# A change to a kernel

A Trainium2 kernel in raw Bass. Each change is traced through the code before it is run; then its result is given, and at the end why.

## The inputs

From the reference program:

~~~python
kernel_name = 'mk_gnn_resnorm_d2_gnn_r32_482ac2'
~~~

The reference program's inputs, by name, type and shape:

~~~text
x: float32 [3125, 16]
src: int32 [103125]
dst: int32 [103125]
edge_attr_3: float32 [103125, 3]
edge_attr_48: float32 [103125, 48]
edge_type_8: int32 [103125]
L0_gnn_fc0_w1: float32 [48, 48]
L0_gnn_fc0_b1: float32 [48]
L0_gnn_fc0_w2: float32 [48, 320]
L0_gnn_fc0_b2: float32 [320]
L0_gnn_fc1_w1: float32 [48, 48]
L0_gnn_fc1_b1: float32 [48]
L0_gnn_fc1_w2: float32 [48, 320]
L0_gnn_fc1_b2: float32 [320]
L0_gnn_bn0_gs: float32 [16]
L0_gnn_bn0_bs: float32 [16]
L0_gnn_bn0_gv: float32 [4]
L0_gnn_bn1_gs: float32 [16]
L0_gnn_bn1_bs: float32 [16]
L1_gnn_W1: float32 [8, 16, 32]
L1_gnn_root1: float32 [16, 32]
L1_gnn_b1: float32 [32]
L1_gnn_W2: float32 [8, 32, 16]
L1_gnn_root2: float32 [32, 16]
L1_gnn_b2: float32 [16]
~~~

## The kernel

This version passes the check below. Parts that the changes do not touch are left out, as marked.

~~~python
import concourse.bass as bass
from concourse import mybir
from contextlib import ExitStack
NODES, EDGES = 3125, 103125
NS, NV, NREL, HID = 16, 4, 8, 32
FD = 3 * NS
EPS = 1e-5
P = 128
TILE_G = 4
GROUP = TILE_G * P
STEPS = -(-EDGES // (2 * GROUP))
GROUPS = 2 * STEPS
TILES = GROUPS * TILE_G
LO4, LO8, LO16 = 784, 392, 196
NPAD = 4 * LO4
CH = 98
C4, C8, C16 = LO4 // CH, LO8 // CH, LO16 // CH
NQ = NPAD // CH
Y1_EACH = 2 * C8
F1 = NS + 3 * NV + 1
M1 = 4 * F1
FT = NS + 3 * NV + NREL
RT = NV + FT
NW1 = (NS + NV) * NS
H1AT = 64
HROWS = FD + 1
PADS = NPAD - NODES
LOW_ACT = 3
assert STEPS * 2 * GROUP >= EDGES and NODES < NPAD and PADS <= CH
K_IOTA, K_H29, K_H32, K_H16, K_END = 0, LO4, LO4 + M1, LO4 + M1 + P, LO4 + M1 + 2 * P
Q_ID, Q_CNT, Q_SUM, Q_SQ, Q_B0, Q_B1, Q_S16 = 0, P, P + M1, P + 2 * M1, P + 3 * M1, 2 * P + 3 * M1, 3 * P + 3 * M1
Q_PAD4 = 4 * P + 3 * M1
Q_ISS, Q_PAD8, Q_END = Q_PAD4 + 1, Q_PAD4 + 2, Q_PAD4 + 3
def gnn_kernel(nc, x, dst, src, typ, attr, vec, w1, fcb, w2a, w2b, bn0, bn1, rw1, rr1, rb1, rw2, rr2, rb2,
               cst16, cst32, out):
    f32, bf16, f16, i32 = mybir.dt.float32, mybir.dt.bfloat16, mybir.dt.float16, mybir.dt.int32
    ALU, ACT, AX = mybir.AluOpType, mybir.ActivationFunctionType, mybir.AxisListType.X
    ds = bass.ds
    hid_d = nc.dram_tensor("hid_d", (GROUPS, HROWS, GROUP), f32, kind="Internal").ap()
    row_d = nc.dram_tensor("row_d", (NPAD, FT), f32, kind="Internal").ap()
    cidx_d = nc.dram_tensor("cidx_d", (P, TILES), i32, kind="Internal").ap()
    y1_d = nc.dram_tensor("y1_d", (NPAD * NREL, HID), f32, kind="Internal").ap()
    y2_d = nc.dram_tensor("y2_d", (NPAD * NREL, NS), f32, kind="Internal").ap()
    ctx = ExitStack()
    with ctx:
        def sb(name, shape, dt=f32):
            return ctx.enter_context(nc.sbuf_tensor(name, shape, dt))
        def sem(name):
            return ctx.enter_context(nc.semaphore(name))
        def sems(name):
            return [sem(f"{name}{b}") for b in range(2)]
        k16, k32 = sb("k16", [P, K_END], f16), sb("k32", [P, Q_END])
        w1_s, fcb_s = sb("w1_s", [P, H1AT + HROWS]), sb("fcb_s", [H1AT + HROWS, 1])
        w2a_s, w2b_s = sb("w2a_s", [H1AT + HROWS, NW1]), sb("w2b_s", [H1AT + HROWS, NW1])
        bn0_s, bn1_s = sb("bn0_s", [M1, 2]), sb("bn1_s", [P, 2])
        rb1_s, rb2_s = sb("rb1_s", [P, 1]), sb("rb2_s", [P, 1])
        rw1_s = sb("rw1_s", [P, 8, NREL * HID])
        rr1_s = sb("rr1_s", [P, 2, 4, HID])
        rw2_s = sb("rw2_s", [P, 4, NREL * NS])
        rr2_s = sb("rr2_s", [P, 2, 8, NS])
        src_i, dst_i, typ_i = sb("src_i", [P, TILES], i32), sb("dst_i", [P, TILES], i32), sb("typ_i", [P, TILES], i32)
        cidx_i = sb("cidx_i", [P, TILES], i32)
        typ_f = sb("typ_f", [P, TILES])
        s_hi4, s_lo4, s_hi8, s_lo8 = (sb(n, [P, TILES]) for n in ("s_hi4", "s_lo4", "s_hi8", "s_lo8"))
        d_hi4, d_lo4, d_hi8, d_lo8 = (sb(n, [P, TILES]) for n in ("d_hi4", "d_lo4", "d_hi8", "d_lo8"))
        d_lo16, d_seg, bit = sb("d_lo16", [P, TILES]), sb("d_seg", [P, TILES]), sb("bit", [P, TILES])
        early = sb("early", [P, TILES * NREL // 2])
        vec_s = early[:, 0:3 * TILES].rearrange("p (t c) -> p t c", c=3)
        tsel = early[:, :].bitcast(bf16).rearrange("p (t r) -> p t r", r=NREL)
        sh = sb("sh", [P, TILES, 3])
        norm = sb("norm", [P, TILES])
        we = sb("we", [P, TILES])
        ix = [sb(f"ix{b}", [P, TILE_G], i32) for b in range(2)]
        attr_s = [sb(f"attr{b}", [P, GROUP]) for b in range(2)]
        hid = [sb(f"hid{b}", [H1AT + HROWS, GROUP]) for b in range(2)]
        rows = [sb(f"rows{b}", [P, TILE_G * RT]) for b in range(2)]
        low = [sb(f"low{b}", [P, TILE_G, LO4], bf16) for b in range(2)]
        high = [sb(f"high{b}", [P, TILE_G * P], bf16) for b in range(2)]
        dist = sb("dist", [P, TILE_G * P], bf16)
        ldist = sb("ldist", [P, LOW_ACT, LO8], bf16)
        ddist = sb("ddist", [P, TILE_G, LO16], bf16)
        dlow = [sb(f"dlow{b}", [P, TILE_G, LO16], bf16) for b in range(2)]
        dseg = [sb(f"dseg{b}", [P, TILE_G, P], bf16) for b in range(2)]
        stk = [sb(f"stk{b}", [P, 3, TILE_G * P], bf16) for b in range(2)]
        prod = sb("prod", [P, 2, 2 * NW1])
        msg = [sb(f"msg{b}", [P, TILE_G * (NV + F1)]) for b in range(2)]
        part = sb("part", [P, 3, TILE_G * HID], bf16)
# ... lines 88 to 97 left out
        xr = sb("xr", [CH, C8, 8 * NS])
        x1 = sb("x1", [CH, C8, 8 * NS])
        x2 = sb("x2", [CH, C8, 8 * NS])
        x1t = sb("x1t", [P, LO8])
        ht = sb("ht", [P, LO4])
        ysb = sb("ysb", [CH, C8 * 8 * NREL * HID])
        lnm, lnv, lnr = sb("lnm", [CH, NQ]), sb("lnv", [CH, NQ]), sb("lnr", [CH, NQ])
        lnd = sb("lnd", [CH, NQ, NS])
        PS = ctx.enter_context(nc.psum_tensor("PS", [P, 8, 512], f32))
        ACC, CNT, HP, WP = 0, 2, 3, 4
        s_small, s_edge, s_x = sem("small_loaded"), sem("edge_arrays_loaded"), sem("x_rows_loaded")
        s_blk, s_zero = sem("block_weights_loaded"), sem("cleared")
        s_ix = [sems(f"index_loaded{n}_") for n in range(4)]
        s_gat = [sems(f"rows_gathered{n}_") for n in range(4)]
        s_in = [sems(f"net_input_loaded{n}_") for n in range(2)]
        s_hid, s_relu, s_hst = sem("hidden_made"), sem("hidden_rectified"), sems("hidden_stored")
        s_w = [sem(f"weights_made{n}") for n in range(2)]
        s_prod = [sem(f"products_made{n}") for n in range(2)]
        s_red = [sem(f"messages_made{n}") for n in range(4)]
        s_cast0 = [sem(f"first_part_cut{n}") for n in range(4)]
        s_cast1 = [sem(f"second_part_cut{n}") for n in range(4)]
        s_sub = [sem(f"rest_left{n}") for n in range(4)]
        s_mask = [sem(f"hi_onehot{n}") for n in range(4)]
# ... lines 121 to 128 left out
        s_clear, s_dif, s_hold = sem("operands_cleared"), [sem(f"distances_made{n}") for n in range(4)], sem("scalar_may_go")
        def k(col, n, rows_=P):
            return k32[0:rows_, col:col + n]
        HIGH = [(M1, K_H29, s_hi4), (P, K_H16, s_hi8), (P, K_H32, d_hi4), (P, K_H16, d_hi8)]
        LOW = [(s_lo4, LO4), (s_lo8, LO8), (d_lo4, LO4), (d_lo8, LO8)]
        MESSAGE = [F1, NS, HID, NS]
        REDUCTIONS = [3, 1, 1, 1]
        def message(n, b):
            f, before = MESSAGE[n], NV if n == 0 else 0
            return msg[b][:, 0:TILE_G * (before + f)].rearrange("p (t f) -> p t f", f=before + f)[:, :, before:]
        def parts(n, m):
            return part[:, m, 0:TILE_G * MESSAGE[n]].rearrange("p (t f) -> p t f", f=MESSAGE[n])
        def rests(n):
            return rest[:, 0:TILE_G * MESSAGE[n]].rearrange("p (t f) -> p t f", f=MESSAGE[n])
        def groups(eng, step):
            step(0, 0)
            step(1, 1)
            with eng.Fori(1, STEPS) as i:
                step(2 * i, 0)
                step(2 * i + 1, 1)
        def pipelined(eng, step):
            step(0, 0)
            step(1, 1)
            with eng.Fori(1, STEPS - 1) as i:
                step(2 * i, 0)
                step(2 * i + 1, 1)
            step(GROUPS - 2, 0)
            step(GROUPS - 1, 1)
        def first(g, n=2):
            return isinstance(g, int) and g < n
        def last_group(g):
            return isinstance(g, int) and g == GROUPS - 1
        def turn(g, b):
            return g // 2 + 1 if isinstance(g, int) else (g - b) // 2 + 1
        block = ctx.enter_context(nc.Block())
        @block.sync
        def _(eng):
            eng.dma_start(vec_s, vec).then_inc(s_edge, 16)
            for t, s in ((typ_i, typ), (src_i, src), (dst_i, dst)):
                eng.dma_start(t[:, :], s).then_inc(s_edge, 16)
            eng.wait_ge(s_clear, 1)
            for t, s in ((k16, cst16), (w1_s[0:FD], w1), (fcb_s, fcb), (w2a_s[0:HROWS], w2a),
                         (w2b_s[H1AT:H1AT + HROWS], w2b)):
                eng.dma_start(t[:, :], s).then_inc(s_small, 16)
            def load_late():
                for t, s in ((k32, cst32), (bn0_s, bn0), (bn1_s, bn1), (rb1_s, rb1), (rb2_s, rb2)):
                    eng.dma_start(t[:, :], s).then_inc(s_late, 16)
                xv = x.rearrange("(h c p) f -> c p h f", c=C8, p=CH)
                for c in range(C8):
                    eng.dma_start(xr[:, c, :].rearrange("p (h f) -> p h f", h=8), xv[c]).then_inc(s_x, 16)
                eng.wait_ge(s_zero, 1)
                for h in range(8):
                    eng.dma_start(rw1_s[h * NS:(h + 1) * NS, h, :], rw1).then_inc(s_blk, 16)
                    eng.dma_start(rr1_s[h * NS:(h + 1) * NS, h % 2, h // 2, :], rr1).then_inc(s_blk, 16)
                    eng.dma_start(rr2_s[(h // 2) * HID:(h // 2 + 1) * HID, h % 2, h, :], rr2).then_inc(s_blk, 16)
                for h in range(4):
                    eng.dma_start(rw2_s[h * HID:(h + 1) * HID, h, :], rw2).then_inc(s_blk, 16)
            def load_ix(n, g, b, idx):
                if not first(g):
                    eng.wait_ge(s_gat[n][b], (turn(g, b) - 1) * (16 * TILE_G))
                at = ds(g * TILE_G, TILE_G) if not isinstance(g, int) else slice(g * TILE_G, (g + 1) * TILE_G)
                eng.dma_start(ix[b][:, :], idx[:, at]).then_inc(s_ix[n][b], 16)
            def pass1(g, b):
                load_ix(0, g, b, dst)
                if not first(g):
                    eng.wait_ge(s_hid, g - 1)
                at = ds(g * GROUP, GROUP) if not isinstance(g, int) else slice(g * GROUP, (g + 1) * GROUP)
                eng.dma_start(attr_s[b][0:FD, :], attr[:, at]).then_inc(s_in[0][b], 16)
            groups(eng, pass1)
            load_late()
# ... lines 199 to 201 left out
            def pass2(g, b):
                load_ix(1, g, b, dst)
                if not first(g):
                    eng.wait_ge(s_w[1], 2 * (g - 1))
                at = ds(g, 1) if not isinstance(g, int) else slice(g, g + 1)
                eng.dma_start(hid[b][H1AT:H1AT + HROWS, :], hid_d[at, :, :].rearrange("a k n -> k (a n)")).then_inc(s_in[1][b], 16)
            eng.wait_ge(s_w[0], 2 * GROUPS)
            groups(eng, pass2)
            eng.wait_ge(s_pre, 1)
            eng.dma_start(cidx_d, cidx_i[:, :]).then_inc(s_cidx, 16)
            eng.wait_ge(s_cidx, 16)
            for b in range(2):
                eng.wait_ge(s_gat[1][b], 16 * TILE_G * STEPS)
            yd = y1_d.rearrange("(h c p r) f -> c p h (r f)", h=8, c=C8, p=CH)
            for c in range(C8):
                eng.wait_ge(s_ysb, 2 * (c + 1))
                eng.wait_ge(s_yact, 2 * (c + 1))
                eng.dma_start(yd[c], ysb[:, c * 8 * NREL * HID:(c + 1) * 8 * NREL * HID]
                              .rearrange("p (h r) -> p h r", h=8)).then_inc(s_tab, 16)
            groups(eng, lambda g, b: load_ix(2, g, b, cidx_d))
            for b in range(2):
                eng.wait_ge(s_gat[2][b], 16 * TILE_G * STEPS)
            yd = y2_d.rearrange("(h c p r) f -> c p h (r f)", h=4, c=C4, p=CH)
            for c in range(C4):
                even, odd = Y1_EACH + c // 2 + 1, Y1_EACH + (c + 1) // 2
                eng.wait_ge(s_ysb, even)
                eng.wait_ge(s_yact, odd)
                eng.dma_start(yd[c], ysb[:, c * 512:(c + 1) * 512].rearrange("p (h r) -> p h r", h=4))\
                   .then_inc(s_tab, 16)
            groups(eng, lambda g, b: load_ix(3, g, b, cidx_d))
            eng.wait_ge(s_node, NODE_OUT)
            ov = out.rearrange("(h c p) f -> c p h f", c=C8, p=CH)
            for c in range(C8):
                eng.dma_start(ov[c], x2[:, c, :].rearrange("p (h f) -> p h f", h=8)).then_inc(s_out, 16)
            eng.wait_ge(s_out, 16 * C8)
        @block.gpsimd
        def _(eng):
            for t in (w1_s, w2a_s, w2b_s, attr_s[0], attr_s[1]):
                last = eng.memset(t[:, :], 0.0)
            last.then_inc(s_clear, 1)
            for t in (rw1_s, rw2_s):
                eng.memset(t[:, :, :], 0.0)
            for t in (rr1_s, rr2_s):
                last = eng.memset(t[:, :, :, :], 0.0)
            last.then_inc(s_zero, 1)
            eng.wait_ge(s_zero, 1)
            def gather(n, g, b, table, width, used, room=0):
                eng.wait_ge(s_ix[n][b], 16 * turn(g, b))
                if not first(g):
                    used(g)
                eng.sem_inc(s_go, 1)
                for u in range(TILE_G):
                    eng.indirect_dma_start(rows[b][:, u * (width + room) + room:(u + 1) * (width + room)], None, table,
                                           bass.IndirectOffsetOnAxis(ix[b][:, u:u + 1], 0)).then_inc(s_gat[n][b], 16)
            groups(eng, lambda g, b: gather(0, g, b, x, NS, lambda g: eng.wait_ge(s_prod[0], 2 * (g - 1))))
            eng.wait_ge(s_prod[0], 2 * GROUPS)
            eng.wait_ge(s_tab, 16)
            groups(eng, lambda g, b: gather(1, g, b, row_d, FT, lambda g: eng.wait_ge(s_prod[1], 2 * (g - 1)), NV))
            eng.wait_ge(s_prod[1], 2 * GROUPS)
            eng.wait_ge(s_tab, 16 * (1 + C8))
            groups(eng, lambda g, b: gather(2, g, b, y1_d, HID, lambda g: eng.wait_ge(s_red[2], g - 1)))
            eng.wait_ge(s_red[2], GROUPS)
            eng.wait_ge(s_tab, 16 * (1 + C8 + C4))
            groups(eng, lambda g, b: gather(3, g, b, y2_d, NS, lambda g: eng.wait_ge(s_red[3], g - 1)))
        @block.tensor
        def _(eng):
            mm = nc.tensor.matmul
            eng.wait_ge(s_small, 80)
            def scatter(n, g, b, cols, lo, halves):
                eng.wait_ge(s_stk[n], g + 1)
                for u in range(TILE_G):
                    for part_ in range(3):
                        for half in range(halves):
                            last = mm(PS[0:cols, ACC + half, 0:LO8], stk[b][:, part_, u * cols:(u + 1) * cols],
                                      low[b][:, u, half * LO8:(half + 1) * LO8], start=False, stop=True,
                                      skip_group_check=True)
                    if n == 0:
                        last = mm(PS[:, CNT, 0:LO16], dseg[b][:, u, :], dlow[b][:, u, :], start=False, stop=True,
                                  skip_group_check=True)
                last.then_inc(s_scat[n], 1)
            def make_hidden(g, b):
                eng.wait_ge(s_in[0][b], 16 * turn(g, b))
                if not (isinstance(g, int) and g == 0):
                    eng.wait_ge(s_relu, g)
                mm(PS[0:H1AT + HROWS, HP, :], w1_s[:, :], attr_s[b][:, :], start=True, stop=True).then_inc(s_hid, 1)
            def make_weights(n, g, w2, ready):
                b_ready, b = ready
                b_ready()
                for h in range(2):
                    if not (isinstance(g, int) and g == 0):
                        eng.wait_ge(s_prod[n], 2 * g - 1 + h)
                    for u in range(2):
                        last = mm(PS[:, WP + 2 * h + u, 0:NW1], hid[b][:, (2 * h + u) * P:(2 * h + u + 1) * P],
                                  w2[:, :], start=True, stop=True)
                    last.then_inc(s_w[n], 1)
            def step1(g, b):
                make_weights(0, g, w2a_s, (lambda: eng.wait_ge(s_relu, g + 1), b))
                if not last_group(g):
                    make_hidden(g + 1, 1 - b)
                if not first(g):
                    scatter(0, g - 2, b, M1, LO4, 2)
            eng.wait_ge(s_node, 1)
            for half in range(2):
                mm(PS[:, ACC + half, 0:LO8], zeros[:, 0:P], zeros[:, 0:LO8], start=True, stop=True, skip_group_check=True)
            mm(PS[:, CNT, 0:LO16], zeros[:, 0:P], zeros[:, 0:LO16], start=True, stop=True, skip_group_check=True)\
                .then_inc(s_scat[0], 1)
            make_hidden(0, 0)
            pipelined(eng, step1)
            for g in (GROUPS - 2, GROUPS - 1):
                scatter(0, g, g % 2, M1, LO4, 2)
            pe = [0]
            def done(ins):
                pe[0] += 1
                ins.then_inc(s_pe, 1)
# ... lines 316 to 336 left out
            eng.wait_ge(s_node, NODE_ROWS1)
            mm(PS[:, ACC, 0:LO8], zeros[:, 0:P], zeros[:, 0:LO8], start=True, stop=True, skip_group_check=True)\
                .then_inc(s_scat[1], 1)
            def step2(g, b):
                make_weights(1, g, w2b_s, (lambda: eng.wait_ge(s_in[1][b], 16 * turn(g, b)), b))
                if not first(g):
                    scatter(1, g - 2, b, P, LO8, 1)
            groups(eng, step2)
            for g in (GROUPS - 2, GROUPS - 1):
                scatter(1, g, g % 2, P, LO8, 1)
            eng.wait_ge(s_node, NODE_SUM2)
# ... lines 348 to 379 left out
            def scatter4(g, b):
                eng.wait_ge(s_stk[3], g + 1)
                for u in range(TILE_G):
                    for part_ in range(3):
                        last = mm(PS[:, 2, 0:LO8], stk[b][:, part_, u * P:(u + 1) * P], low[b][:, u, 0:LO8],
                                  start=False, stop=True, skip_group_check=True)
                last.then_inc(s_scat[3], 1)
# ... lines 387 to 393 left out
        def _(eng):
            act = nc.scalar.activation
            shf = sh[:, :, :].rearrange("p t c -> p (t c)")
            eng.wait_ge(s_edge, 64)
            act(shf, early[:, 0:3 * TILES], ACT.Square).then_inc(s_rt, 1)
            eng.wait_ge(s_sqrt, 2)
            act(norm[:, :], norm[:, :], ACT.Sqrt).then_inc(s_rt, 1)
            eng.wait_ge(s_small, 80)
            def tile(g, u):
                return ds(g * TILE_G + u, 1) if not isinstance(g, int) else slice(g * TILE_G + u, g * TILE_G + u + 1)
            def distances(n, g):
                cols, kcol, hi = HIGH[n]
                if not first(g, 1):
                    eng.wait_ge(s_mask[n], g)
                eng.sem_inc(s_hold, 1)
                for u in range(TILE_G):
                    last = act(dist[:, u * cols:(u + 1) * cols], k16[:, kcol:kcol + cols], ACT.Abs,
                               bias=hi[:, tile(g, u)], scale=-1.0)
                    if n == 0:
                        last = act(ddist[:, u, :], k16[:, K_IOTA:K_IOTA + LO16], ACT.Abs,
                                   bias=d_lo16[:, tile(g, u)], scale=-1.0)
                    if n == 1 and u < LOW_ACT:
                        last = act(ldist[:, u, :], k16[:, K_IOTA:K_IOTA + LO8], ACT.Abs,
                                   bias=s_lo8[:, tile(g, u)], scale=-1.0)
                last.then_inc(s_dif[n], 1)
            def masks(n, g, b):
                cols = HIGH[n][0]
                if not first(g):
                    eng.wait_ge(s_scat[n], g)
                eng.wait_ge(s_dif[n], g + 1)
                if n == 0:
                    act(dlow[b][:, :, :], ddist[:, :, :], ACT.Relu, bias=1.0, scale=-1.0)
                if n == 1:
                    act(low[b][:, 0:LOW_ACT, 0:LO8], ldist[:, :, :], ACT.Relu, bias=1.0, scale=-1.0)
                act(high[b][:, 0:TILE_G * cols], dist[:, 0:TILE_G * cols], ACT.Relu, bias=1.0, scale=-1.0)\
                    .then_inc(s_mask[n], 1)
            def casts(n, g, b):
                w = TILE_G * MESSAGE[n]
                eng.wait_ge(s_red[n], (g + 1) * REDUCTIONS[n])
                if not first(g, 1):
                    eng.wait_ge(s_stk[n], g)
                act(parts(n, 0), message(n, b), ACT.Copy).then_inc(s_cast0[n], 1)
                eng.wait_ge(s_sub[n], 2 * g + 1)
                act(part[:, 1, 0:w], rest[:, 0:w], ACT.Copy).then_inc(s_cast1[n], 1)
            def behind(n, g, b):
                if not first(g, 1):
                    casts(n, g - 1, 1 - b)
                    masks(n, g - 1, 1 - b)
            def finish(n):
                casts(n, GROUPS - 1, 1)
                masks(n, GROUPS - 1, 1)
            eng.wait_ge(s_edge_made, 1)
            act(shf, shf, ACT.Copy, scale=3.0 ** 0.5).then_inc(s_rt, 1)
            def rectify(g, b):
                eng.wait_ge(s_hid, g + 1)
                if not first(g):
                    eng.wait_ge(s_w[0], 2 * (g - 1))
                    eng.wait_ge(s_hst[b], 16 * (turn(g, b) - 1))
                act(hid[b][:, :], PS[0:H1AT + HROWS, HP, :], ACT.Relu, bias=fcb_s[:, 0:1]).then_inc(s_relu, 1)
            def store_hidden(g, b):
                eng.wait_ge(s_relu, g + 1)
                at = ds(g, 1) if not isinstance(g, int) else slice(g, g + 1)
                eng.dma_start(hid_d[at, :, :].rearrange("a k n -> k (a n)"), hid[b][H1AT:H1AT + HROWS, :])\
                   .then_inc(s_hst[b], 16)
            def pass1(g, b):
                behind(0, g, b)
                if not last_group(g):
                    rectify(g + 1, 1 - b)
                distances(0, g)
                if not last_group(g):
                    store_hidden(g + 1, 1 - b)
            rectify(0, 0)
            store_hidden(0, 0)
            pipelined(eng, pass1)
            finish(0)
            def root(n, value):
                eng.wait_ge(s_node, value)
                act(st[0:n, 3:4], st[0:n, 3:4], ACT.Sqrt).then_inc(s_act, 1)
            root(M1, NODE_VAR1)
            act(shf, shf, ACT.Copy, scale=3.0 ** -0.5).then_inc(s_rt, 1)
            eng.wait_ge(s_node, NODE_ROWS1)
            eng.dma_start(row_d.rearrange("(q p) f -> p q f", p=CH), r2[:, :, :]).then_inc(s_tab, 16)
            def pass2(g, b):
                behind(1, g, b)
                distances(1, g)
# ... lines 479 to 481 left out
            root(P, NODE_VAR2)
            eng.wait_ge(s_node, NODE_LN1)
            act(lnr[:, :], lnv[:, :], ACT.Sqrt).then_inc(s_act, 1)
            y1v = ysb[:, :].rearrange("p (n m) -> p n m", m=512)
            def odd_rows(count, before):
                for n in range(1, count, 2):
                    eng.wait_ge(s_pe, before + n + 1)
                    act(y1v[:, n, :], PS[0:CH, 4 + n % 4, :], ACT.Copy).then_inc(s_yact, 1)
            odd_rows(4 * C8, 9)
            def relational(n):
                def step(g, b):
                    behind(n, g, b)
                    distances(n, g)
                pipelined(eng, step)
                finish(n)
            relational(2)
            eng.wait_ge(s_scat[2], 1 + GROUPS)
            for half in range(2):
                last = act(ht[:, half * LO8:(half + 1) * LO8], PS[:, ACC + half, 0:LO8], ACT.Relu, bias=rb1_s[:, 0:1])
            last.then_inc(s_act, 1)
            eng.wait_ge(s_tab, 16 * (1 + C8))
            odd_rows(C4, 9 + 4 * C8)
            relational(3)
            eng.wait_ge(s_node, NODE_LN2)
            act(lnr[:, :], lnv[:, :], ACT.Sqrt).then_inc(s_act, 1)
            eng.wait_ge(s_tab, 16 * (1 + C8 + C4))
        @block.vector
        def _(eng):
            v = nc.vector
            node = [0]
            def link(ins):
                node[0] += 1
                ins.then_inc(s_node, 1)
                eng.wait_ge(s_node, node[0])
            def at(name, value):
                assert node[0] == value, (name, node[0])
# ... lines 518 to 523 left out
            def step(ins):
                chain[0] += 1
                ins.then_inc(s_sqrt, 1)
                eng.wait_ge(s_sqrt, chain[0])
# ... lines 528 to 530 left out
            def split4(i, hi4, lo4):
                step(v.tensor_copy(lo4[:, :], i[:, :]))
                step(v.tensor_scalar(hi4[:, :], lo4[:, :], float(LO4), None, ALU.is_ge))
                for m in (2, 3):
                    step(v.scalar_tensor_tensor(hi4[:, :], lo4[:, :], float(m * LO4), hi4[:, :], ALU.is_ge, ALU.add))
                step(v.scalar_tensor_tensor(lo4[:, :], hi4[:, :], -float(LO4), lo4[:, :], ALU.mult, ALU.add))
            def split8(hi4, lo4, hi8, lo8):
                step(v.tensor_scalar(bit[:, :], lo4[:, :], float(LO8), None, ALU.is_ge))
                step(v.scalar_tensor_tensor(hi8[:, :], hi4[:, :], 2.0, bit[:, :], ALU.mult, ALU.add))
                step(v.scalar_tensor_tensor(lo8[:, :], bit[:, :], -float(LO8), lo4[:, :], ALU.mult, ALU.add))
# ... lines 541 to 553 left out
            def later_arrays():
                split8(s_hi4, s_lo4, s_hi8, s_lo8)
                v.tensor_tensor(tsel, k16[:, K_IOTA:K_IOTA + NREL].unsqueeze(1).broadcast_to([P, TILES, NREL]),
                                typ_f[:, :].unsqueeze(2).broadcast_to([P, TILES, NREL]), ALU.is_equal)\
                 .then_inc(s_rest, 1)
                step(v.tensor_copy(bit[:, :], src_i[:, :]))
                step(v.scalar_tensor_tensor(bit[:, :], bit[:, :], float(NREL), typ_f[:, :], ALU.mult, ALU.add))
                v.tensor_copy(cidx_i[:, :], bit[:, :]).then_inc(s_pre, 1)
                eng.wait_ge(s_rest, 1)
            eng.wait_ge(s_small, 80)
            eng.wait_ge(s_rt, 3)
            def tile(g, u):
                return ds(g * TILE_G + u, 1) if not isinstance(g, int) else slice(g * TILE_G + u, g * TILE_G + u + 1)
            def tiles(g):
                return ds(g * TILE_G, TILE_G) if not isinstance(g, int) else slice(g * TILE_G, (g + 1) * TILE_G)
            def first_rest(n, g, b):
                eng.wait_ge(s_cast0[n], g + 1)
                v.tensor_tensor(rests(n), message(n, b), parts(n, 0), ALU.subtract).then_inc(s_sub[n], 1)
            def second_rest(n, g, b):
                w = TILE_G * MESSAGE[n]
                eng.wait_ge(s_cast1[n], g + 1)
                v.tensor_tensor(part[:, 2, 0:w], rest[:, 0:w], part[:, 1, 0:w], ALU.subtract).then_inc(s_sub[n], 1)
                if not first(g):
                    eng.wait_ge(s_scat[n], g)
                lo, width = LOW[n]
                for u in range(TILE_G):
                    if n == 0:
                        v.tensor_scalar(dseg[b][:, u, :], k16[:, K_IOTA:K_IOTA + P], d_seg[:, tile(g, u)], None,
                                        ALU.is_equal)
                    if n != 1 or u >= LOW_ACT:
                        v.tensor_scalar(low[b][:, u, 0:width], k16[:, K_IOTA:K_IOTA + width], lo[:, tile(g, u)], None,
                                        ALU.is_equal)
            def stack(n, g, b):
                f, w = MESSAGE[n], TILE_G * MESSAGE[n]
                a = HIGH[n][0] // f
                eng.wait_ge(s_mask[n], g + 1)
                eng.wait_ge(s_sub[n], 2 * g + 2)
                for m in range(3):
                    last = v.tensor_tensor(
                        stk[b][:, m, 0:w * a].rearrange("p (t h f) -> p t h f", h=a, f=f),
                        high[b][:, 0:w * a].rearrange("p (t h f) -> p t h f", h=a, f=f),
                        part[:, m, 0:w].rearrange("p (t f) -> p t f", f=f).unsqueeze(2).broadcast_to([P, TILE_G, a, f]),
                        ALU.mult)
                last.then_inc(s_stk[n], 1)
            def finish(n):
                first_rest(n, GROUPS - 1, 1)
                second_rest(n, GROUPS - 1, 1)
                stack(n, GROUPS - 1, 1)
            def products(n, g, h, x_in, nj, ni):
                eng.wait_ge(s_w[n], 2 * g + 1 + h)
                v.tensor_tensor(prod[:, h, :].rearrange("p (t j i) -> p t j i", t=2, j=nj),
                                PS[:, WP + 2 * h:WP + 2 * h + 2, 0:NW1].rearrange("p t (j i) -> p t j i", j=nj),
                                x_in[:, 2 * h:2 * h + 2, :].unsqueeze(2).broadcast_to([P, 2, nj, ni]),
                                ALU.mult).then_inc(s_prod[n], 1)
            def pass1(g, b):
                if not first(g, 1):
                    first_rest(0, g - 1, 1 - b)
                eng.wait_ge(s_gat[0][b], 16 * TILE_G * turn(g, b))
                xg = rows[b][:, 0:TILE_G * NS].rearrange("p (t f) -> p t f", f=NS)
                mv = msg[b][:, :].rearrange("p (t f) -> p t f", f=NV + F1)
                for h in range(2):
                    products(0, g, h, xg, NV + NS, NS)
                if not first(g, 1):
                    second_rest(0, g - 1, 1 - b)
                for h in range(2):
                    eng.wait_ge(s_prod[0], 2 * g + 1 + h)
                    pv = prod[:, h, :].rearrange("p (t j i) -> p t j i", t=2, j=NV + NS)
                    v.tensor_reduce(mv[:, 2 * h:2 * h + 2, 0:NV + NS], pv, AX, ALU.add).then_inc(s_red[0], 1)
                if not first(g, 1):
                    stack(0, g - 1, 1 - b)
                eng.wait_ge(s_red[0], 3 * g + 2)
                v.tensor_tensor(mv[:, :, NV + NS:NV + NS + 3 * NV].rearrange("p t (j c) -> p t j c", c=3),
                                mv[:, :, 0:NV].unsqueeze(3).broadcast_to([P, TILE_G, NV, 3]),
                                sh[:, tiles(g), :].unsqueeze(2).broadcast_to([P, TILE_G, NV, 3]),
                                ALU.mult).then_inc(s_red[0], 1)
            groups(eng, pass1)
            finish(0)
            at("start", 2)
            eng.wait_ge(s_scat[0], 1 + GROUPS)
            link(v.tensor_copy(acc[0:M1, :].rearrange("p (a n) -> p a n", a=2), PS[0:M1, ACC:ACC + 2, 0:LO8]))
            link(v.tensor_scalar(cdt[:, :], PS[:, CNT, 0:LO16], 1.0, None, ALU.max))
# ... lines 635 to 641 left out
                def clear_pads():
                    link(v.tensor_scalar(acc[0:n, width - PADS:width], acc[0:n, width - PADS:width],
                                         k(pad_col, 1, n), None, ALU.mult))
# ... lines 645 to 681 left out
            def gathered2(g, b):
                eng.wait_ge(s_gat[1][b], 16 * TILE_G * turn(g, b))
                rv = rows[b][:, :].rearrange("p (t f) -> p t f", f=RT)
                v.tensor_tensor(uvec[:, :, :, :], rv[:, :, NV + NS:NV + NS + 3 * NV].rearrange("p t (j c) -> p t j c", c=3),
                                sh[:, tiles(g), :].unsqueeze(2).broadcast_to([P, TILE_G, NV, 3]), ALU.mult).then_inc(s_u, 1)
                v.tensor_tensor(tval[:, :, :], tsel[:, tiles(g), :], rv[:, :, RT - NREL:RT], ALU.mult).then_inc(s_t, 1)
                eng.wait_ge(s_u, 2 * g + 1)
                v.tensor_reduce(rv[:, :, 0:NV], uvec[:, :, :, :], AX, ALU.add).then_inc(s_u, 1)
                eng.wait_ge(s_t, 2 * g + 1)
                v.tensor_reduce(we[:, tiles(g)], tval[:, :, :], AX, ALU.add).then_inc(s_t, 1)
            def pass2(g, b):
# ... lines 693 to 701 left out
                for h in range(2):
                    eng.wait_ge(s_prod[1], 2 * g + 1 + h)
                    pv = prod[:, h, :].rearrange("p (t j i) -> p t j i", t=2, j=NS)
                    last = v.tensor_reduce(mv[:, 2 * h:2 * h + 2, :], pv, AX, ALU.add)
# ... lines 706 to 712 left out
            finish(1)
            eng.wait_ge(s_scat[1], 1 + GROUPS)
            link(v.scalar_tensor_tensor(acc[:, 0:LO8], PS[:, ACC, 0:LO8], (NS + NV) ** -0.5, rec[:, 0:LO8],
                                        ALU.mult, ALU.mult))
# ... lines 717 to 737 left out
            eng.wait_ge(s_pe, 8)
            eng.wait_ge(s_x, 16 * C8)
            stage = layer_norm(2, xr, x1, 3)
            next(stage)
# ... lines 742 to 744 left out
            eng.wait_ge(s_pe, 9)
            link(v.tensor_copy(x1t[:, :], PS[:, 3, 0:LO8]))
            at("x1t", NODE_X1T)
            y1v = ysb[:, :].rearrange("p (n m) -> p n m", m=512)
            for n in range(0, 4 * C8, 2):
                eng.wait_ge(s_pe, 10 + n)
                v.tensor_copy(y1v[:, n, :], PS[0:CH, 4 + n % 4, :]).then_inc(s_ysb, 1)
            def relational(n):
                f = MESSAGE[n]
                def step(g, b):
                    eng.wait_ge(s_gat[n][b], 16 * TILE_G * turn(g, b))
                    v.tensor_tensor(msg[b][:, 0:TILE_G * f].rearrange("p (t f) -> p t f", f=f),
                                    rows[b][:, 0:TILE_G * f].rearrange("p (t f) -> p t f", f=f),
                                    we[:, tiles(g)].unsqueeze(2).broadcast_to([P, TILE_G, f]), ALU.mult).then_inc(s_red[n], 1)
                    if not first(g, 1):
                        first_rest(n, g - 1, 1 - b)
                        second_rest(n, g - 1, 1 - b)
                        stack(n, g - 1, 1 - b)
                groups(eng, step)
                finish(n)
            relational(2)
            eng.wait_ge(s_tab, 16 * (1 + C8))
            for n in range(0, C4, 2):
                eng.wait_ge(s_pe, 10 + 4 * C8 + n)
                v.tensor_copy(y1v[:, n, :], PS[0:CH, 4 + n % 4, :]).then_inc(s_ysb, 1)
            relational(3)
            eng.wait_ge(s_scat[3], 1 + GROUPS)
            link(v.tensor_scalar(acc[:, 0:LO8], PS[:, 2, 0:LO8], rb2_s[:, 0:1], None, ALU.add))
            at("b2", NODE_B2)
# ... lines 774 to 793 left out
NODE_OUT = NODE_LN2 + 2
ACT_H = 4
PE_OUT = 9 + 4 * C8 + C4 + 1
# ... lines 797 to 816 left out
def kernel(**inputs):
# ... lines 818 to 822 left out
    def edges(v, fill):
        full = np.full((slots,) + v.shape[1:], fill, v.dtype)
        full[:EDGES] = v
        return np.ascontiguousarray(full.reshape((TILES, P) + v.shape[1:]).swapaxes(0, 1))
# ... lines 827 to 832 left out
    for n, at in ((0, 0), (1, H1AT)):
        w1[:, at:at + FD] = a[f"L0_gnn_fc{n}_w1"]
        fcb[at:at + FD, 0] = a[f"L0_gnn_fc{n}_b1"]
        fcb[at + FD, 0] = 1
    def weights(n):
        w = np.concatenate([a[f"L0_gnn_fc{n}_w2"], a[f"L0_gnn_fc{n}_b2"][None]])
        s, v = w[:, :NS * NS].reshape(HROWS, NS, NS), w[:, NS * NS:]
        if n == 0:
            w = np.concatenate([v.reshape(HROWS, NS, NV), s], 2)
        else:
            w = np.concatenate([v.reshape(HROWS, NV, NS), s], 1)
        return np.ascontiguousarray(w.transpose(0, 2, 1).reshape(HROWS, NW1))
# ... lines 845 to 847 left out
    bn1 = np.tile(np.stack([a["L0_gnn_bn1_gs"], a["L0_gnn_bn1_bs"]], 1), (8, 1))
    c16, c32 = _constants(np)
    arrays = {
# ... lines 851 to 854 left out
        "rr1": a["L1_gnn_root1"], "rb1": np.tile(a["L1_gnn_b1"], 4)[:, None],
        "rw2": np.ascontiguousarray(a["L1_gnn_W2"].transpose(1, 0, 2).reshape(HID, NREL * NS)),
        "rr2": a["L1_gnn_root2"], "rb2": np.tile(a["L1_gnn_b2"], 8)[:, None], "cst16": c16, "cst32": c32,
# ... lines 858 to 860 left out
    args = [nc.dram_tensor(n, v.shape, mybir.dt.from_np(v.dtype), kind="ExternalInput").ap() for n, v in arrays.items()]
    out = nc.dram_tensor("out", (NPAD, NS), mybir.dt.float32, kind="ExternalOutput").ap()
# ... lines 863 to 866 left out
~~~

## The check

Each version is built for the chip and then run in the instruction-level simulator with its race detector on. The run must end, and the outputs must be finite and agree with the reference within bounds. A version can fail by a data race, a semaphore race, a deadlock, NaN or inf, wrong values, a read of memory that it has not written, or a refusal by the build. The simulator fills memory that was never written with NaN and refuses most reads of bytes that still belong to an earlier tile. The race detector takes semaphore waits and drains, with what follows from them, as order. Queue order serves between TensorE's matmuls and transposes, except in the row-tile case below; on another engine it does not order a compute instruction's write after an earlier compute instruction's read, whatever the distance. It also counts as data races, when nothing orders them, two engines on one PSUM bank and 32-partition quadrant, reads included; two matmuls from different row tiles of one tiling mode into one bank and quadrant; and two Pool instructions in which different Q7 cores both read or both write the same 16 partitions, the cores being counted from each operand's start partition. A wait on an engine's compute instruction covers its earlier compute instructions. Most reads of SBUF or PSUM bytes last written under another tensor's name are refused, padding included.

## Change 1, to the kernel above

~~~diff
--- before.py
+++ after.py
@@ -25,6 +25,7 @@
 H1AT = 64
 HROWS = FD + 1
 PADS = NPAD - NODES
+SEG_ACT = 2
 LOW_ACT = 3
 assert STEPS * 2 * GROUP >= EDGES and NODES < NPAD and PADS <= CH
 K_IOTA, K_H29, K_H32, K_H16, K_END = 0, LO4, LO4 + M1, LO4 + M1 + P, LO4 + M1 + 2 * P
@@ -33,7 +34,7 @@
 Q_ISS, Q_PAD8, Q_END = Q_PAD4 + 1, Q_PAD4 + 2, Q_PAD4 + 3
 def gnn_kernel(nc, x, dst, src, typ, attr, vec, w1, fcb, w2a, w2b, bn0, bn1, rw1, rr1, rb1, rw2, rr2, rb2,
                cst16, cst32, out):
-    f32, bf16, f16, i32 = mybir.dt.float32, mybir.dt.bfloat16, mybir.dt.float16, mybir.dt.int32
+    f32, bf16, f16, i32, f32r = mybir.dt.float32, mybir.dt.bfloat16, mybir.dt.float16, mybir.dt.int32, mybir.dt.float32r
     ALU, ACT, AX = mybir.AluOpType, mybir.ActivationFunctionType, mybir.AxisListType.X
     ds = bass.ds
     hid_d = nc.dram_tensor("hid_d", (GROUPS, HROWS, GROUP), f32, kind="Internal").ap()
@@ -58,7 +59,9 @@
         rr1_s = sb("rr1_s", [P, 2, 4, HID])
         rw2_s = sb("rw2_s", [P, 4, NREL * NS])
         rr2_s = sb("rr2_s", [P, 2, 8, NS])
-        src_i, dst_i, typ_i = sb("src_i", [P, TILES], i32), sb("dst_i", [P, TILES], i32), sb("typ_i", [P, TILES], i32)
+        w2a_top, w2a_rest = sb("w2a_top", [H1AT + HROWS, NW1], f32r), sb("w2a_rest", [H1AT + HROWS, NW1], f32r)
+        ysb = sb("ysb", [P, C8 * 8 * NREL * HID])
+        src_i, dst_i, typ_i = (ysb[:, m * TILES:(m + 1) * TILES].bitcast(i32) for m in range(3))
         cidx_i = sb("cidx_i", [P, TILES], i32)
         typ_f = sb("typ_f", [P, TILES])
         s_hi4, s_lo4, s_hi8, s_lo8 = (sb(n, [P, TILES]) for n in ("s_hi4", "s_lo4", "s_hi8", "s_lo8"))
@@ -73,12 +76,14 @@
         ix = [sb(f"ix{b}", [P, TILE_G], i32) for b in range(2)]
         attr_s = [sb(f"attr{b}", [P, GROUP]) for b in range(2)]
         hid = [sb(f"hid{b}", [H1AT + HROWS, GROUP]) for b in range(2)]
+        cut = [sb(f"cut{b}", [H1AT + HROWS, GROUP], f32r) for b in range(2)]
         rows = [sb(f"rows{b}", [P, TILE_G * RT]) for b in range(2)]
         low = [sb(f"low{b}", [P, TILE_G, LO4], bf16) for b in range(2)]
         high = [sb(f"high{b}", [P, TILE_G * P], bf16) for b in range(2)]
         dist = sb("dist", [P, TILE_G * P], bf16)
         ldist = sb("ldist", [P, LOW_ACT, LO8], bf16)
         ddist = sb("ddist", [P, TILE_G, LO16], bf16)
+        sdist = sb("sdist", [P, SEG_ACT, P], bf16)
         dlow = [sb(f"dlow{b}", [P, TILE_G, LO16], bf16) for b in range(2)]
         dseg = [sb(f"dseg{b}", [P, TILE_G, P], bf16) for b in range(2)]
         stk = [sb(f"stk{b}", [P, 3, TILE_G * P], bf16) for b in range(2)]
@@ -100,7 +105,6 @@
         x2 = sb("x2", [CH, C8, 8 * NS])
         x1t = sb("x1t", [P, LO8])
         ht = sb("ht", [P, LO4])
-        ysb = sb("ysb", [CH, C8 * 8 * NREL * HID])
         lnm, lnv, lnr = sb("lnm", [CH, NQ]), sb("lnv", [CH, NQ]), sb("lnr", [CH, NQ])
         lnd = sb("lnd", [CH, NQ, NS])
         PS = ctx.enter_context(nc.psum_tensor("PS", [P, 8, 512], f32))
@@ -111,6 +115,7 @@
         s_gat = [sems(f"rows_gathered{n}_") for n in range(4)]
         s_in = [sems(f"net_input_loaded{n}_") for n in range(2)]
         s_hid, s_relu, s_hst = sem("hidden_made"), sem("hidden_rectified"), sems("hidden_stored")
+        s_top, s_cut, s_wcut = sem("hidden_top_cut"), sem("hidden_rest_left"), sem("weights_cut")
         s_w = [sem(f"weights_made{n}") for n in range(2)]
         s_prod = [sem(f"products_made{n}") for n in range(2)]
         s_red = [sem(f"messages_made{n}") for n in range(4)]
@@ -168,7 +173,7 @@
                 eng.dma_start(t[:, :], s).then_inc(s_edge, 16)
             eng.wait_ge(s_clear, 1)
             for t, s in ((k16, cst16), (w1_s[0:FD], w1), (fcb_s, fcb), (w2a_s[0:HROWS], w2a),
-                         (w2b_s[H1AT:H1AT + HROWS], w2b)):
+                         (w2a_s[H1AT:H1AT + HROWS], w2a), (w2b_s[H1AT:H1AT + HROWS], w2b)):
                 eng.dma_start(t[:, :], s).then_inc(s_small, 16)
             def load_late():
                 for t, s in ((k32, cst32), (bn0_s, bn0), (bn1_s, bn1), (rb1_s, rb1), (rb2_s, rb2)):
@@ -216,7 +221,7 @@
             for c in range(C8):
                 eng.wait_ge(s_ysb, 2 * (c + 1))
                 eng.wait_ge(s_yact, 2 * (c + 1))
-                eng.dma_start(yd[c], ysb[:, c * 8 * NREL * HID:(c + 1) * 8 * NREL * HID]
+                eng.dma_start(yd[c], ysb[0:CH, c * 8 * NREL * HID:(c + 1) * 8 * NREL * HID]
                               .rearrange("p (h r) -> p h r", h=8)).then_inc(s_tab, 16)
             groups(eng, lambda g, b: load_ix(2, g, b, cidx_d))
             for b in range(2):
@@ -226,7 +231,7 @@
                 even, odd = Y1_EACH + c // 2 + 1, Y1_EACH + (c + 1) // 2
                 eng.wait_ge(s_ysb, even)
                 eng.wait_ge(s_yact, odd)
-                eng.dma_start(yd[c], ysb[:, c * 512:(c + 1) * 512].rearrange("p (h r) -> p h r", h=4))\
+                eng.dma_start(yd[c], ysb[0:CH, c * 512:(c + 1) * 512].rearrange("p (h r) -> p h r", h=4))\
                    .then_inc(s_tab, 16)
             groups(eng, lambda g, b: load_ix(3, g, b, cidx_d))
             eng.wait_ge(s_node, NODE_OUT)
@@ -236,6 +241,8 @@
             eng.wait_ge(s_out, 16 * C8)
         @block.gpsimd
         def _(eng):
+            for t in (cut[0], cut[1]):
+                eng.memset(t[:, :].bitcast(f32), 0.0)
             for t in (w1_s, w2a_s, w2b_s, attr_s[0], attr_s[1]):
                 last = eng.memset(t[:, :], 0.0)
             last.then_inc(s_clear, 1)
@@ -253,7 +260,12 @@
                 for u in range(TILE_G):
                     eng.indirect_dma_start(rows[b][:, u * (width + room) + room:(u + 1) * (width + room)], None, table,
                                            bass.IndirectOffsetOnAxis(ix[b][:, u:u + 1], 0)).then_inc(s_gat[n][b], 16)
-            groups(eng, lambda g, b: gather(0, g, b, x, NS, lambda g: eng.wait_ge(s_prod[0], 2 * (g - 1))))
+            def pass1(g, b):
+                gather(0, g, b, x, NS, lambda g: eng.wait_ge(s_prod[0], 2 * (g - 1)))
+                eng.wait_ge(s_top, g + 1)
+                nc.gpsimd.tensor_tensor(cut[b][H1AT:H1AT + HROWS, :], hid[b][0:HROWS, :], cut[b][0:HROWS, :].bitcast(f32),
+                                        ALU.subtract).then_inc(s_cut, 1)
+            groups(eng, pass1)
             eng.wait_ge(s_prod[0], 2 * GROUPS)
             eng.wait_ge(s_tab, 16)
             groups(eng, lambda g, b: gather(1, g, b, row_d, FT, lambda g: eng.wait_ge(s_prod[1], 2 * (g - 1)), NV))
@@ -266,7 +278,7 @@
         @block.tensor
         def _(eng):
             mm = nc.tensor.matmul
-            eng.wait_ge(s_small, 80)
+            eng.wait_ge(s_small, 96)
             def scatter(n, g, b, cols, lo, halves):
                 eng.wait_ge(s_stk[n], g + 1)
                 for u in range(TILE_G):
@@ -281,23 +293,23 @@
                 last.then_inc(s_scat[n], 1)
             def make_hidden(g, b):
                 eng.wait_ge(s_in[0][b], 16 * turn(g, b))
-                if not (isinstance(g, int) and g == 0):
+                if not first(g, 1):
                     eng.wait_ge(s_relu, g)
                 mm(PS[0:H1AT + HROWS, HP, :], w1_s[:, :], attr_s[b][:, :], start=True, stop=True).then_inc(s_hid, 1)
-            def make_weights(n, g, w2, ready):
-                b_ready, b = ready
-                b_ready()
+            def make_weights(n, g, rows_, weights):
                 for h in range(2):
-                    if not (isinstance(g, int) and g == 0):
+                    if not first(g, 1):
                         eng.wait_ge(s_prod[n], 2 * g - 1 + h)
                     for u in range(2):
-                        last = mm(PS[:, WP + 2 * h + u, 0:NW1], hid[b][:, (2 * h + u) * P:(2 * h + u + 1) * P],
-                                  w2[:, :], start=True, stop=True)
+                        for m, w2 in enumerate(weights):
+                            last = mm(PS[:, WP + 2 * h + u, 0:NW1], rows_[:, (2 * h + u) * P:(2 * h + u + 1) * P],
+                                      w2, start=m == 0, stop=m == len(weights) - 1)
                     last.then_inc(s_w[n], 1)
             def step1(g, b):
-                make_weights(0, g, w2a_s, (lambda: eng.wait_ge(s_relu, g + 1), b))
-                if not last_group(g):
-                    make_hidden(g + 1, 1 - b)
+                eng.wait_ge(s_cut, g + 1)
+                make_weights(0, g, cut[b], [w2a_top[:, :], w2a_rest[:, :]])
+                if not (isinstance(g, int) and g >= GROUPS - 2):
+                    make_hidden(g + 2, b)
                 if not first(g):
                     scatter(0, g - 2, b, M1, LO4, 2)
             eng.wait_ge(s_node, 1)
@@ -306,6 +318,8 @@
             mm(PS[:, CNT, 0:LO16], zeros[:, 0:P], zeros[:, 0:LO16], start=True, stop=True, skip_group_check=True)\
                 .then_inc(s_scat[0], 1)
             make_hidden(0, 0)
+            make_hidden(1, 1)
+            eng.wait_ge(s_wcut, 1)
             pipelined(eng, step1)
             for g in (GROUPS - 2, GROUPS - 1):
                 scatter(0, g, g % 2, M1, LO4, 2)
@@ -338,7 +352,8 @@
             mm(PS[:, ACC, 0:LO8], zeros[:, 0:P], zeros[:, 0:LO8], start=True, stop=True, skip_group_check=True)\
                 .then_inc(s_scat[1], 1)
             def step2(g, b):
-                make_weights(1, g, w2b_s, (lambda: eng.wait_ge(s_in[1][b], 16 * turn(g, b)), b))
+                eng.wait_ge(s_in[1][b], 16 * turn(g, b))
+                make_weights(1, g, hid[b], [w2b_s[:, :]])
                 if not first(g):
                     scatter(1, g - 2, b, P, LO8, 1)
             groups(eng, step2)
@@ -398,7 +413,7 @@
             act(shf, early[:, 0:3 * TILES], ACT.Square).then_inc(s_rt, 1)
             eng.wait_ge(s_sqrt, 2)
             act(norm[:, :], norm[:, :], ACT.Sqrt).then_inc(s_rt, 1)
-            eng.wait_ge(s_small, 80)
+            eng.wait_ge(s_small, 96)
             def tile(g, u):
                 return ds(g * TILE_G + u, 1) if not isinstance(g, int) else slice(g * TILE_G + u, g * TILE_G + u + 1)
             def distances(n, g):
@@ -412,6 +427,9 @@
                     if n == 0:
                         last = act(ddist[:, u, :], k16[:, K_IOTA:K_IOTA + LO16], ACT.Abs,
                                    bias=d_lo16[:, tile(g, u)], scale=-1.0)
+                    if n == 0 and u < SEG_ACT:
+                        last = act(sdist[:, u, :], k16[:, K_IOTA:K_IOTA + P], ACT.Abs,
+                                   bias=d_seg[:, tile(g, u)], scale=-1.0)
                     if n == 1 and u < LOW_ACT:
                         last = act(ldist[:, u, :], k16[:, K_IOTA:K_IOTA + LO8], ACT.Abs,
                                    bias=s_lo8[:, tile(g, u)], scale=-1.0)
@@ -423,6 +441,7 @@
                 eng.wait_ge(s_dif[n], g + 1)
                 if n == 0:
                     act(dlow[b][:, :, :], ddist[:, :, :], ACT.Relu, bias=1.0, scale=-1.0)
+                    act(dseg[b][:, 0:SEG_ACT, :], sdist[:, :, :], ACT.Relu, bias=1.0, scale=-1.0)
                 if n == 1:
                     act(low[b][:, 0:LOW_ACT, 0:LO8], ldist[:, :, :], ACT.Relu, bias=1.0, scale=-1.0)
                 act(high[b][:, 0:TILE_G * cols], dist[:, 0:TILE_G * cols], ACT.Relu, bias=1.0, scale=-1.0)\
@@ -447,7 +466,7 @@
             def rectify(g, b):
                 eng.wait_ge(s_hid, g + 1)
                 if not first(g):
-                    eng.wait_ge(s_w[0], 2 * (g - 1))
+                    eng.wait_ge(s_cut, g - 1)
                     eng.wait_ge(s_hst[b], 16 * (turn(g, b) - 1))
                 act(hid[b][:, :], PS[0:H1AT + HROWS, HP, :], ACT.Relu, bias=fcb_s[:, 0:1]).then_inc(s_relu, 1)
             def store_hidden(g, b):
@@ -457,13 +476,15 @@
                    .then_inc(s_hst[b], 16)
             def pass1(g, b):
                 behind(0, g, b)
-                if not last_group(g):
-                    rectify(g + 1, 1 - b)
+                ends = isinstance(g, int) and g >= GROUPS - 2
+                if not ends:
+                    rectify(g + 2, b)
                 distances(0, g)
-                if not last_group(g):
-                    store_hidden(g + 1, 1 - b)
-            rectify(0, 0)
-            store_hidden(0, 0)
+                if not ends:
+                    store_hidden(g + 2, b)
+            for b in range(2):
+                rectify(b, b)
+                store_hidden(b, b)
             pipelined(eng, pass1)
             finish(0)
             def root(n, value):
@@ -482,7 +503,7 @@
             root(P, NODE_VAR2)
             eng.wait_ge(s_node, NODE_LN1)
             act(lnr[:, :], lnv[:, :], ACT.Sqrt).then_inc(s_act, 1)
-            y1v = ysb[:, :].rearrange("p (n m) -> p n m", m=512)
+            y1v = ysb[0:CH, :].rearrange("p (n m) -> p n m", m=512)
             def odd_rows(count, before):
                 for n in range(1, count, 2):
                     eng.wait_ge(s_pe, before + n + 1)
@@ -560,7 +581,7 @@
                 step(v.scalar_tensor_tensor(bit[:, :], bit[:, :], float(NREL), typ_f[:, :], ALU.mult, ALU.add))
                 v.tensor_copy(cidx_i[:, :], bit[:, :]).then_inc(s_pre, 1)
                 eng.wait_ge(s_rest, 1)
-            eng.wait_ge(s_small, 80)
+            eng.wait_ge(s_small, 96)
             eng.wait_ge(s_rt, 3)
             def tile(g, u):
                 return ds(g * TILE_G + u, 1) if not isinstance(g, int) else slice(g * TILE_G + u, g * TILE_G + u + 1)
@@ -577,7 +598,7 @@
                     eng.wait_ge(s_scat[n], g)
                 lo, width = LOW[n]
                 for u in range(TILE_G):
-                    if n == 0:
+                    if n == 0 and u >= SEG_ACT:
                         v.tensor_scalar(dseg[b][:, u, :], k16[:, K_IOTA:K_IOTA + P], d_seg[:, tile(g, u)], None,
                                         ALU.is_equal)
                     if n != 1 or u >= LOW_ACT:
@@ -605,9 +626,16 @@
                                 PS[:, WP + 2 * h:WP + 2 * h + 2, 0:NW1].rearrange("p t (j i) -> p t j i", j=nj),
                                 x_in[:, 2 * h:2 * h + 2, :].unsqueeze(2).broadcast_to([P, 2, nj, ni]),
                                 ALU.mult).then_inc(s_prod[n], 1)
+            def cut_top(g, b):
+                eng.wait_ge(s_relu, g + 1)
+                if not first(g):
+                    eng.wait_ge(s_w[0], 2 * (g - 1))
+                v.tensor_copy(cut[b][0:HROWS, :], hid[b][0:HROWS, :]).then_inc(s_top, 1)
             def pass1(g, b):
                 if not first(g, 1):
                     first_rest(0, g - 1, 1 - b)
+                if not last_group(g):
+                    cut_top(g + 1, 1 - b)
                 eng.wait_ge(s_gat[0][b], 16 * TILE_G * turn(g, b))
                 xg = rows[b][:, 0:TILE_G * NS].rearrange("p (t f) -> p t f", f=NS)
                 mv = msg[b][:, :].rearrange("p (t f) -> p t f", f=NV + F1)
@@ -626,7 +654,10 @@
                                 mv[:, :, 0:NV].unsqueeze(3).broadcast_to([P, TILE_G, NV, 3]),
                                 sh[:, tiles(g), :].unsqueeze(2).broadcast_to([P, TILE_G, NV, 3]),
                                 ALU.mult).then_inc(s_red[0], 1)
-            groups(eng, pass1)
+            step(v.tensor_copy(w2a_top[:, :], w2a_s[:, :]))
+            v.tensor_tensor(w2a_rest[:, :], w2a_s[:, :], w2a_top[:, :].bitcast(f32), ALU.subtract).then_inc(s_wcut, 1)
+            cut_top(0, 0)
+            pipelined(eng, pass1)
             finish(0)
             at("start", 2)
             eng.wait_ge(s_scat[0], 1 + GROUPS)
@@ -745,7 +776,7 @@
             eng.wait_ge(s_pe, 9)
             link(v.tensor_copy(x1t[:, :], PS[:, 3, 0:LO8]))
             at("x1t", NODE_X1T)
-            y1v = ysb[:, :].rearrange("p (n m) -> p n m", m=512)
+            y1v = ysb[0:CH, :].rearrange("p (n m) -> p n m", m=512)
             for n in range(0, 4 * C8, 2):
                 eng.wait_ge(s_pe, 10 + n)
                 v.tensor_copy(y1v[:, n, :], PS[0:CH, 4 + n % 4, :]).then_inc(s_ysb, 1)
~~~

### Trace

1. Hunks, in order.
- `SEG_ACT = 2`, dtype name `f32r`.
- New tensors `w2a_top`, `w2a_rest` [113, 320] f32r. `ysb` widens to 128 partitions and moves up; `src_i`, `dst_i`, `typ_i` become i32 views of it.
- New `cut[0..1]` [113, 512] f32r and `sdist` [128, 2, 128] bf16. New semaphores `s_top`, `s_cut`, `s_wcut`.
- Sync: a sixth `s_small` DMA, into `w2a_s[64:113]`; the y1 and y2 stores read `ysb[0:CH]`.
- Pool: memsets of `cut`; in pass 1 a subtract after each gather, on `s_top` and `s_cut`.
- TensorE: `s_small` 96; `make_weights` takes a list of weights; `step1` uses `cut` and makes hidden g+2; a prologue `make_hidden(1, 1)`.
- ScalarE: `sdist` and part of `dseg`; `rectify` waits on `s_cut` and runs two groups ahead.
- VectorE: `dseg` only for u >= 2; `cut_top`; the weight cut; `pipelined` in place of `groups`.

2. Constants. STEPS = ceil(103125/1024) = 101, GROUPS = 202, TILES = 808. FD = 48, HROWS = 49, H1AT + HROWS = 113, NW1 = 320. LO8 = 392 and C8 = 4, so `ysb` has 4·8·8·32 = 8192 columns, and three views of 808 need 2424. Bytes per partition: +2560 (weights) +4096 (`cut`) +512 (`sdist`) −9696 (three index tensors), so space shrinks.

3. Is the arithmetic still the same? `cut` rows 0–48 hold T, the f32r form of hid[0:49]; rows 64–112 hold hid − T; rows 49–63 are memset to zero. `w2a_s` now carries w2a at rows 0–48 and again at 64–112, with zeros between from its memset. The two accumulating matmuls give (T + R)·top + (T + R)·rest, which is hid·w2a up to the rounding of the small remainders. Row 48 is the constant one from `fcb[at + FD, 0] = 1`, so it is copied too. Values hold.

4. Are the new matmuls legal? Stationary is 113×128 f32r, moving is 320 columns f32r, output one PSUM bank of 1280 bytes in fp32. `start=m == 0, stop=m == len(weights) - 1` opens and ends each group in its own bank 4–7 before the next bank starts, so no open group shares a bank. For pass 2 the list has one fp32 entry and both flags are set. Both f32r operands are produced by f32r writes, except the zero memset through `bitcast(f32)`. The Trainium skill does not say whether a builder check objects to that; zero is exact in either form.

5. Who writes `w2a_top` and `w2a_rest` before the first read? VectorE does, after `eng.wait_ge(s_small, 96)`, which now counts six DMAs. `step(v.tensor_copy(w2a_top...` waits on its own `s_sqrt` increment before the subtract reads it. The subtract increments `s_wcut`, and TensorE waits for 1 before `pipelined(eng, step1)`. ScalarE's wait of `s_sqrt` at 2 is lower and is met by the first two chain links as before.

6. Memsets of `cut`: Pool issues them before the memset carrying `s_clear`. Sync waits for `s_clear`, then issues the `s_small` DMAs, and VectorE waits for 96. So `cut_top` follows both memsets. The Pool subtract waits `s_top`, so it follows them as well, including across Q7 cores, whose mapping differs because its output starts at partition 64. Successive subtracts share one mapping per operand, and a subtract reads 0–48 and writes 64–112, which do not overlap. Pool touches only SBUF here, as the PSUM page of the Trainium skill requires.

7. Reuse of `cut[b]`, g = 2: `cut_top(2, 0)` waits `s_relu` 3 and `s_w[0]` 2. Two increments mean both halves of `make_weights(0)` are complete, and these waited for `s_cut` 1, so Pool's read of the top rows is over too. Pool's write for g = 2 waits `s_top` 3, which inherits this. In the middle, g = 100 waits `s_w[0]` 198, covering group 98. The last, g = 201, waits 400, covering group 199.

8. Reuse of `hid[b]`: the old `s_w[0]` wait in `rectify` covered TensorE's read. Readers now are `cut_top`, the Pool subtract and the store DMA. `eng.wait_ge(s_cut, g - 1)` for g = 2 is 1: subtract 0 done, which itself waited for `s_top` 1. `s_hst[b]` at 16·(turn − 1) = 16 covers the store. At g = 201 the waits are 200 and 1600, both matching group 199. In pass 2, sync overwrites `hid[b][64:113]` after `s_w[0]` 404, which follows `s_cut` 202 and every rectify; the last stores' wait is not visible in the printed lines (199 to 201 are left out), and that obligation is unchanged.

9. Could running two ahead deadlock? Prologue: hidden 0 → rectify 0 → hidden 1 (waits `s_relu` 1) → rectify 1. VectorE `cut_top(0, 0)` needs `s_relu` 1; pass1(0) then does `cut_top(1, 1)` on `s_relu` 2. Pool gathers group 0 and subtracts: `s_cut` 1. TensorE weights 0, then hidden 2 on `s_relu` 2. ScalarE's `rectify(2, 0)` needs `s_hid` 3 and `s_cut` 1, both available.

10. Middle trip g. ScalarE first does casts and masks for g−1; casts need `s_red[0]` 3g, finished in VectorE pass1(g−1), and `s_sub` 2g−1 from `first_rest(g-1)`, which VectorE places before `cut_top(g+1)`. That `cut_top` needs rectify g+1 (ScalarE trip g−1) and weights g−1. ScalarE's `rectify(g+2)` needs hidden g+2, which needs weights g; those need `s_cut` g+1 and products of g−1. `s_cut` g+1 needs `cut_top(g)`, done in VectorE trip g−1, and gather g, which needs products g−2. Each arrow goes back to an earlier trip or an earlier place, and no cycle appears.

11. Attribute loads: hidden g+2 needs load g+2, which waits `s_hid` g+1 and, through `load_ix`, gather g. Gather g precedes subtract g on Pool, so this too is backward. Tail: trips 200 and 201 skip hidden and rectify; the loop ends at g = 199, giving hidden 201. VectorE trip 200 makes cut 201 and trip 201 skips. The counts end at 202 for `s_hid`, `s_relu`, `s_top` and `s_cut`.

12. PSUM bank 3: `make_hidden(g)` waits `s_relu` g, so the ScalarE read of g−1 is over. Banks 4–7: half h waits `s_prod` 2g−1+h, the reader of the same half in g−1. No engine pair meets in a bank there.

13. `dseg`: ScalarE writes tiles 0–1 in `masks` after `s_scat[0]` g, which with the initial increment means scatter g−2 is finished. VectorE writes tiles 2–3, disjoint bytes. TensorE reads after `s_stk`, which follows `s_mask`; the `high` act carrying it comes after the `dseg` act. `sdist` is rewritten only after `s_mask[0]` g. |iota − d_seg| then relu(1 − x) gives exact one-hots for integers. Whether `d_seg` is ready at `s_edge_made` rests on left-out lines; `d_lo16` already needed that wait.

14. `ysb` views: the DMAs write under the name `ysb` and VectorE reads under it. `later_arrays` waits after copying `src_i`. The y1 writes come much later, after `x1t`; ScalarE's odd rows wait for TensorE products, and VectorE's chain of `link` waits is well past those reads. Rows 98–127 are not read by the stores, which slice `0:CH`.

15. Weighing: no printed access lacks an order. The riskiest new access is the overwrite of `cut[b]`, closed by `eng.wait_ge(s_w[0], 2 * (g - 1))`. Residual risk lies in f32r acceptance by the builder and in unseen lines. The forecast is a pass.

Verdict before the run: it passes the check (chance of passing: 80 in 100).

### Result

The version passed the check.

## Why change 1 passed

A near version was refused by the build:

~~~text
AssertionError: ran out of SBUF while allocating tensor lnv (dt.float32[98, 32]); need 128B, have 64B (base=229280, top=229344)
  line 894, in kernel: gnn_kernel(nc, *args, out)
  line 109, in gnn_kernel: lnm, lnv, lnr = sb("lnm", [CH, NQ]), sb("lnv", [CH, NQ]), sb("lnr", [CH, NQ])
  line 49, in sb: return ctx.enter_context(nc.sbuf_tensor(name, shape, dt))
~~~

From that version to this one (the hunks that bear on the fault; 7 others are left out):

~~~diff
--- before.py
+++ after.py
@@ -62,5 +60,7 @@
         rw2_s = sb("rw2_s", [P, 4, NREL * NS])
         rr2_s = sb("rr2_s", [P, 2, 8, NS])
-        src_i, dst_i, typ_i = sb("src_i", [P, TILES], i32), sb("dst_i", [P, TILES], i32), sb("typ_i", [P, TILES], i32)
+        w2a_top, w2a_rest = sb("w2a_top", [H1AT + HROWS, NW1], f32r), sb("w2a_rest", [H1AT + HROWS, NW1], f32r)
+        ysb = sb("ysb", [P, C8 * 8 * NREL * HID])
+        src_i, dst_i, typ_i = (ysb[:, m * TILES:(m + 1) * TILES].bitcast(i32) for m in range(3))
         cidx_i = sb("cidx_i", [P, TILES], i32)
         typ_f = sb("typ_f", [P, TILES])
@@ -77,6 +77,5 @@
         attr_s = [sb(f"attr{b}", [P, GROUP]) for b in range(2)]
         hid = [sb(f"hid{b}", [H1AT + HROWS, GROUP]) for b in range(2)]
-        ysb = sb("ysb", [P, C8 * 8 * NREL * HID])
-        cut = [ysb[0:H1AT + HROWS, b * GROUP:(b + 1) * GROUP] for b in range(2)]
+        cut = [sb(f"cut{b}", [H1AT + HROWS, GROUP], f32r) for b in range(2)]
         rows = [sb(f"rows{b}", [P, TILE_G * RT]) for b in range(2)]
         low = [sb(f"low{b}", [P, TILE_G, LO4], bf16) for b in range(2)]
~~~

The tightest place is SBUF space. The line that keeps it is `src_i, dst_i, typ_i = (ysb[:, m * TILES:(m + 1) * TILES].bitcast(i32) for m in range(3))`, which places three index arrays of 3232 bytes per partition inside `ysb`.

The near version kept them as tensors of their own and put `cut` inside `ysb` instead. Its message stops at `lnv`, needing 128 bytes with 64 left. `lnv`, `lnr` and `lnd` still needed 128 + 128 + 2048 = 2304 bytes, so it was 2240 short. From that version to this one the index arrays free 9696 bytes and the two `cut` tensors cost 4096. The net saving of these two is 5600. The line of `w2a_top` and `w2a_rest` also enters in the printed hunk, and whether the near version held their 2560 bytes elsewhere is not printed. Even if it did not, a saving of 3040 exceeds 2240. The sum is from the printed shapes and omits the hunks left out; the build shows only that the tensors now fit.

The sharing is sound because the lifetimes are apart: `src_i` is last copied in `later_arrays` under a `step` wait, and the y1 rows enter `ysb` only after `x1t`. Writes and reads both use the name `ysb`. Reuse of `cut[b]` is held by `eng.wait_ge(s_w[0], 2 * (g - 1))`. The rule, that tensors must fit in the partition, comes from the message.

On a chip. No chip run of this version is shown, and a pass in the simulator leaves that open.

The trace in hindsight. The forecast was right. Step 2 decided the space: +2560 +4096 +512 −9696 is −2528, and the earlier kernel was built, so a smaller sum fits too. Step 14 closed the sharing that makes this possible. Steps 7 to 11 recount correctly: waits of 198, 400, 200 and 1600, and counts ending at 202. Step 4's doubt about the zero memset through `bitcast(f32)` is settled for the build by the pass. Steps 8 and 13 leaned in part on left-out lines, the last stores' wait and when `d_seg` is ready; the pass settles both for the checker only.

To carry over. When a change adds SBUF tensors to a nearly full kernel, sum the bytes per partition of what is added and what is folded into another tensor, then check that the folded arrays' last reads come before the host tensor's own first writes.
